# Cross-attention with layer-normed projections, residual addition and output layer norm

A Trainium2 kernel in raw Bass, and a series of changes to it. Each change is traced through the code, then its result is given.

The kernel projects text rows to queries and audio context to keys, layer-norms both, forms softmax scores, multiplies the probabilities by the context and a fused value-output weight, adds a residual and layer-norms the result. The fp32 operands of the projection, score, context and output products are cut into a high and a low part, and such a product is the sum of three matmuls over those parts. Batch 0 has its own set-up code on every engine; the middle batches run in a `Fori` loop and the last batch is written out. PSUM is split into `A = bank[0:4]` and `B = bank[4:8]`, which the tensor engine rewrites many times and the scalar and vector engines read. Counted semaphores, awaited as `done(b, per_batch, i)` or by a plain count, are all that orders one engine against another.

## The inputs

The reference program's inputs, by name, type and shape:

~~~text
x: float32 [16, 512, 512]
ctx_768: float32 [16, 512, 384]
L0_xattn_W_text: float32 [512, 512]
L0_xattn_b_text: float32 [512]
L0_xattn_W_audio: float32 [384, 512]
L0_xattn_b_audio: float32 [512]
L0_xattn_W_out: float32 [512, 512]
L0_xattn_b_out: float32 [512]
L0_xattn_g1: float32 [512]
L0_xattn_beta1: float32 [512]
L0_xattn_g2: float32 [512]
L0_xattn_beta2: float32 [512]
L0_xattn_g_out: float32 [512]
L0_xattn_beta_out: float32 [512]
~~~

## The kernel

This version passes the check below. Parts that the changes do not touch are left out, as marked.

~~~python
import concourse.bass as bass
from concourse import mybir
from contextlib import ExitStack
def cross_attention(nc, x_rows, x_cols, ctx_rows, ctx_cols, w_text, b_text, b_text_col, w_audio, w_audio_t, b_audio, b_audio_col,
                    w_out, b_out, g1, beta1, g2, beta2, g_out, beta_out, out):
    f32 = mybir.dt.float32
    f32r = mybir.dt.float32r
    ALU = mybir.AluOpType
    ACT = mybir.ActivationFunctionType
    AX = mybir.AxisListType
    P = 128
    BATCHES, _, ROWS_H = x_rows.shape
    H = w_out.shape[1]
    D = w_audio.shape[0]
    T = ROWS_H // H
    L = T * P
    KH = H // P
    KD = D // P
    assert T == 4 and KH == 4 and L == 512
    SCALE = float(H) ** -0.5
    EPS = 1e-5
    DMA = 16
    def done(b, per_batch, i):
        return b * per_batch + (i + 1)
    ctx = ExitStack()
    with ctx:
        def sb(name, shape, dt=f32):
            return ctx.enter_context(nc.sbuf_tensor(name, shape, dt))
        def sem(name):
            return ctx.enter_context(nc.semaphore(name))
# ... lines 31 to 42 left out
        MINUS_HALF, EPSILON, ZERO, ONE = range(4)
# ... lines 44 to 63 left out
        bank = [ctx.enter_context(nc.psum_tensor(f"bank{i}", [P, 512], f32)) for i in range(8)]
        A, B = bank[0:4], bank[4:8]
# ... lines 66 to 130 left out
        def _(sp):
            def load_xT(b):
                sp.dma_start(xT_in[:, :, :], x_cols[b, :, :]
                             .rearrange("p (c l) -> p c l", c=KH)).then_inc(s_xTin, DMA)
            def load_cT(b):
                sp.dma_start(cT_in[:, :, :], ctx_cols[b, :, :]
                             .rearrange("p (c l) -> p c l", c=KD)).then_inc(s_cTin, DMA)
            def load_c(b):
                sp.dma_start(c_in[:, :, :], ctx_rows[b, :, :]
                             .rearrange("p (t d) -> p t d", t=T)).then_inc(s_cin, DMA)
            def load_x(b, t):
                sp.dma_start(y[:, t, :], x_rows[b, :, t * H:(t + 1) * H]).then_inc(s_xin[t], DMA)
            def store(b, t):
                sp.dma_start(out[b, :, t * H:(t + 1) * H], y[:, t, :]).then_inc(s_stored[t], DMA)
            for inp, src, w, w_src, landed, w_landed, chunks in (
                    (xT_in, x_cols, wt_in, w_text, s_xT0, s_wt, KH),
                    (cT_in, ctx_cols, wa_in, w_audio, s_cT0, s_wa, KD)):
                for c in range(chunks):
                    sp.dma_start(w[:, c, :], w_src[c * P:(c + 1) * P, :]).then_inc(w_landed[c], DMA)
                    sp.dma_start(inp[:, c, :], src[0, :, c * L:(c + 1) * L]).then_inc(landed[c], DMA)
            sp.wait_ge(s_cTlo, KD)
            load_cT(1)
# ... lines 153 to 157 left out
            for t in range(T):
                load_x(0, t)
            def step(b, next2=True):
                if next2:
                    sp.wait_ge(s_xTlo, done(b + 1, KH, KH - 1))
# ... lines 163 to 167 left out
                for t in range(T + 1):
# ... lines 169 to 171 left out
                    if t:
                        sp.wait_ge(s_stored[t - 1], DMA * (b + 1))
                        load_x(b + 1, t - 1)
            def last_stores(b):
                for t in (1, 2, 3, 0):
                    if t:
                        sp.wait_ge(s_yout_last, t)
                    else:
                        sp.wait_ge(s_yout, done(b, T, 0))
                    store(b, t)
# ... lines 182 to 186 left out
            for t in range(T):
                sp.wait_ge(s_stored[t], DMA * BATCHES)
        @block.tensor
        def _(pe):
            def product(psum, pairs, chunks, before_chunk=lambda k: None, after_chunk=lambda k: None):
                for k in range(chunks):
                    before_chunk(k)
                    for n, (l, r) in enumerate(pairs):
                        last = nc.tensor.matmul(psum, l(k), r(k), start=(k == 0 and n == 0),
                                                stop=(k == chunks - 1 and n == len(pairs) - 1))
                    if k < chunks - 1:
                        after_chunk(k)
                return last
            def halves(t, left_hi, left_lo, right_hi, right_lo):
                rows = slice(t * P, (t + 1) * P)
                lh, ll = (lambda k: left_hi[:, k, rows]), (lambda k: left_lo[:, k, rows])
                rh, rl = (lambda k: right_hi[:, k, :]), (lambda k: right_lo[:, k, :])
                return [(lh, rh), (lh, rl), (ll, rh)]
            def tile_product(t, left_hi, left_lo, right_hi, right_lo, chunks, psum, before_chunk=lambda k: None):
                return product(psum, halves(t, left_hi, left_lo, right_hi, right_lo), chunks, before_chunk)
            def project_as_cut(side, banks, in_hi_made, in_lo_made, w_hi_made, w_lo_made):
                for k in range(side.chunks):
                    for n in range(3):
                        if n == 0:
                            pe.wait_ge(in_hi_made, k + 1)
                            pe.wait_ge(w_hi_made, k + 1)
                        elif n == 1:
                            pe.wait_ge(in_lo_made, k + 1)
                            pe.wait_ge(w_lo_made, k + 1)
                        for c in range(KH):
                            l, r = halves(c, side.w_hi, side.w_lo, side.in_hi, side.in_lo)[n]
                            last = nc.tensor.matmul(banks[c][:, :], l(k), r(k), start=(k == 0 and n == 0),
                                                    stop=(k == side.chunks - 1 and n == 2))
                            if k == side.chunks - 1 and n == 2:
                                last.then_inc(side.product_made, 1)
            def project(side, c, after_chunk=lambda k: None):
                product(B[c][:, :], halves(c, side.w_hi, side.w_lo, side.in_hi, side.in_lo), side.chunks,
                        after_chunk=after_chunk).then_inc(side.product_made, 1)
            def project_audio(b, reused=True):
                pe.wait_ge(s_cTlo, done(b, KD, KD - 1))
                for c in range(KH):
                    if reused:
                        pe.wait_ge(s_y, done(b - 2, T, c))
                    elif c == 0:
                        pe.wait_ge(s_wvlo, KD)
                    project(audio, c)
            def project_text(b, c, after_chunk=lambda k: None):
                pe.wait_ge(s_xTlo, done(b, KH, KH - 1))
                pe.wait_ge(audio.biased, done(b, KH, c))
                project(text, c, after_chunk)
            def sum_partitions(side, b, bank, last_reader):
                pe.wait_ge(*last_reader)
                pe.wait_ge(side.fold_made, done(b, 2, 1))
                nc.tensor.matmul(bank[:, 0:L // 32], same_of_32[:, :], side.folded[:, :], start=True,
                                 stop=True).then_inc(side.summed, 1)
            def spread(side, b, bank):
                pe.wait_ge(side.diag_made, done(b, 2, 1))
                for diag in (diag_hi, diag_lo):
                    last = nc.tensor.matmul(bank[:, :], ones[:, :], diag[:, :, :].rearrange("p t i -> p (t i)"),
                                            start=(diag is diag_hi), stop=(diag is diag_lo))
                last.then_inc(side.spread, 1)
            def set_up_product(k, left, psum, ready):
                last = nc.tensor.matmul(psum, left, wo_in[:, k, :], start=(k == 0), stop=(k == KH - 1))
                if k == KH - 1:
                    last.then_inc(ready, 1)
            def first_scores():
                pe.wait_ge(s_res, 1)
                for k in range(KH):
                    pe.wait_ge(audio.lo_made, k + 1)
                    pe.wait_ge(text.lo_made, k + 1)
                    for t in range(T):
                        for n, (l, r) in enumerate(halves(t, qT_hi, qT_lo, kT_hi, kT_lo)):
                            last = nc.tensor.matmul(A[t][:, :], l(k), r(k), start=(k == 0 and n == 0),
                                                    stop=(k == KH - 1 and n == 2))
                        if k == KH - 1:
                            last.then_inc(s_smm, 1)
            def scores(b, after_tile=lambda t: None):
                pe.wait_ge(text.lo_made, done(b, KH, 0))
                def chunk(k):
                    pe.wait_ge(audio.lo_made, done(b, KH, k))
                    if k:
                        pe.wait_ge(text.lo_made, done(b, KH, k))
                for t in range(T):
                    tile_product(t, qT_hi, qT_lo, kT_hi, kT_lo, KH, A[t][:, :],
                                 chunk if t == 0 else lambda k: None).then_inc(s_smm, 1)
                    after_tile(t)
            def transpose_probs(b, t, j, bank):
                return nc.tensor.transpose(bank[:, t * P:(t + 1) * P], work[:, t, j * P:(j + 1) * P], ident[:, :])
            def probs_t(b):
                pe.wait_ge(s_exp, done(b, T, T - 1))
                for j in range(T):
                    for t in range(T):
                        last = transpose_probs(b, t, j, A[j])
                    last.then_inc(s_ptr, 1)
            def probs_t_of_tile(b, t):
                pe.wait_ge(s_y, done(b - 1, T, T - 1))
                pe.wait_ge(s_exp, done(b, T, t))
                for j in range(T):
                    last = transpose_probs(b, t, j, B[j])
                    if t == T - 1:
                        last.then_inc(s_ptr, 1)
            def probs_ctx(b, i, by_tile=False, after_chunk=lambda k: None):
                pe.wait_ge(s_clo, done(b, T, T - 1))
                def chunk(j):
                    if by_tile or j == 0:
                        pe.wait_ge(s_plo, done(b, T, j if by_tile else T - 1))
                d = slice(i * P, (i + 1) * P)
                ch, cl = (lambda j: c_hi[:, j, d]), (lambda j: c_lo[:, j, d])
                ph, pl = (lambda j: pT_hi[:, j, :]), (lambda j: pT_lo[:, j, :])
                product(A[i][:, :], [(ch, ph), (cl, ph), (ch, pl)], T, chunk, after_chunk).then_inc(s_pcmm, 1)
            def output(b, tiles, next1=True):
                def chunk(k):
                    pe.wait_ge(s_pclo, done(b, KD, k))
                for t in tiles:
                    if next1:
                        pe.wait_ge(text.biased, done(b + 1, KH, t))
                    else:
                        pe.wait_ge(s_plo, done(b, T, T - 1))
                    tile_product(t, pcT_hi, pcT_lo, wv_hi, wv_lo, KD, B[t][:, :],
                                 chunk if t == 0 else lambda k: None).then_inc(s_omm, 1)
            project_as_cut(text, B, s_xThi, s_xTlo, s_wthi, s_wtlo)
            project_as_cut(audio, A, s_cThi, s_cTlo, s_wahi, s_walo)
            pe.wait_ge(s_waT, DMA)
            pe.wait_ge(s_wo, DMA)
            sum_partitions(text, 0, B[3], (text.biased, KH))
            for i in range(KD):
                pe.wait_ge(text.biased, i + 1)
                for k in range(KH):
                    set_up_product(k, waT_in[:, k, i * P:(i + 1) * P], B[i][:, :], s_wvmm)
                    if (i, k) == (1, 0):
                        pe.wait_ge(s_ones, 1)
                        spread(text, 0, B[3])
                    elif (i, k) == (1, 3):
                        sum_partitions(audio, 0, A[3], (audio.biased, KH))
                    elif (i, k) == (2, 3):
                        spread(audio, 0, A[3])
            pe.wait_ge(s_bacols, 1)
            for k in range(KH):
                set_up_product(k, ba_cols[:, k, 0:P], A[0][:, :], s_resmm)
            pe.wait_ge(s_const, 5)
            def step(b, first=False):
                if first:
                    first_scores()
                else:
                    scores(b)
                project_audio(b + 1, reused=not first)
                probs_t(b)
                project_text(b + 1, 0)
                project_text(b + 1, 1)
                sum_partitions(audio, b + 1, A[3], (s_plo, done(b, T, T - 1)))
                project_text(b + 1, 2)
# ... lines 338 to 344 left out
            def last_step(b):
                scores(b, lambda t: t > 1 and probs_t_of_tile(b, t - 2))
                probs_t_of_tile(b, T - 2)
                probs_t_of_tile(b, T - 1)
                for i in range(KD):
                    probs_ctx(b, i, by_tile=True)
                output(b, range(T), next1=False)
            step(0, first=True)
            with pe.Fori(1, BATCHES - 1) as b:
                step(b)
            last_step(BATCHES - 1)
        @block.scalar
        def _(act):
            def cut_xT(b, chunks):
                if 0 in chunks:
                    act.wait_ge(s_xTin, DMA * b)
                for c in chunks:
                    nc.scalar.activation(xT_hi[:, c, :], xT_in[:, c, :], ACT.Copy).then_inc(s_xThi, 1)
            def cut_cT(b):
                act.wait_ge(s_cTin, DMA * b)
                for c in range(KD):
                    nc.scalar.activation(cT_hi[:, c, :], cT_in[:, c, :], ACT.Copy).then_inc(s_cThi, 1)
            def first_hi(side, w, w_hi, w_col, landed, hi_made, w_hi_made):
                for c in range(side.chunks):
                    act.wait_ge(landed[c], DMA)
                    nc.scalar.activation(side.in_hi[:, c, :], side.inT[:, c, :], ACT.Copy).then_inc(hi_made, 1)
                    act.wait_ge(s_wmean, 2 * (w_col + c) + 2)
                    nc.scalar.activation(w_hi[:, c, :], w[:, c, :], ACT.Identity,
                                         bias=w_mean[:, w_col + c:w_col + c + 1]).then_inc(w_hi_made, 1)
            def cut_c(b):
                act.wait_ge(s_cin, DMA * (b + 1))
                for t in range(T):
                    nc.scalar.activation(c_hi[:, t, :], c_in[:, t, :], ACT.Copy).then_inc(s_chi, 1)
            def first_bias_and_squares(side, banks, squares):
                for c in range(KH + 1):
                    if c < KH:
                        act.wait_ge(side.product_made, c + 1)
                        nc.scalar.activation(side.raw[:, c, :], banks[c][:, :], ACT.Identity,
                                             bias=bias_cols[:, side.bias, c:c + 1]).then_inc(side.biased, 1)
                    if c:
                        square(side, 0, (c - 1,), squares, first=True)
            def square(side, b, chunks, squares=squares, first=False):
                if side is text and 0 in chunks and not first:
                    act.wait_ge(audio.fold_made, done(b, 2, 1))
                for c in chunks:
                    act.wait_ge(side.biased, done(b, KH, c))
                    nc.scalar.activation(squares[:, c, :], side.raw[:, c, :], ACT.Square).then_inc(side.squared, 1)
            def variance(side, b, bank):
                act.wait_ge(side.summed, done(b, 1, 0))
                for g in range(4):
                    group = slice(32 * g, 32 * g + 32)
                    nc.scalar.activation(side.var[group, :],
                                         bank[group, 0:L // 32].rearrange("p (t g) -> p g t", g=4)[:, g, :],
                                         ACT.Identity, scale=1.0 / H,
                                         bias=consts[group, EPSILON, 0:1]).then_inc(side.var_made, 1)
            def cut_rstd(side, b):
                act.wait_ge(side.rstd_made, done(b, 1, 0))
                nc.scalar.activation(side.rstd_hi[:, :], side.rstd[:, :], ACT.Copy).then_inc(side.rstd_hi_made, 1)
            def affine_chunk(side, b, c):
                act.wait_ge(side.normed, done(b, KH, c))
                nc.scalar.activation(side.raw[:, c, :], side.raw[:, c, :], ACT.Identity,
                                     scale=cols[:, side.g, c:c + 1],
                                     bias=cols[:, side.beta, c:c + 1]).then_inc(side.affine, 1)
            def cut_chunk(side, b, c):
                act.wait_ge(side.affine, done(b, KH, c))
                nc.scalar.activation(side.hi[:, c, :], side.raw[:, c, :], ACT.Copy).then_inc(side.hi_made, 1)
            def affine(side, b, chunks=range(KH + 1)):
                for c in chunks:
                    if c < KH:
                        affine_chunk(side, b, c)
                    if c:
                        cut_chunk(side, b, c - 1)
            def exps(b, tiles):
                for t in tiles:
                    act.wait_ge(s_sbias, done(b, T, t))
                    nc.scalar.activation(work[:, t, :], A[t][:, :], ACT.Exp, scale=SCALE,
                                         bias=s_bias[:, t:t + 1],
                                         accum_out=p_sum[:, t:t + 1]).then_inc(s_exp, 1)
            def probs_hi(b, banks):
                for j in range(T):
                    act.wait_ge(s_ptr, done(b, T, j))
                    nc.scalar.activation(pT_hi[:, j, :], banks[j][:, :], ACT.Copy).then_inc(s_phi, 1)
            def probs_ctx_hi(b, i):
                act.wait_ge(s_pcmm, done(b, KD, i))
                nc.scalar.activation(pcT_hi[:, i, :], A[i][:, :], ACT.Copy).then_inc(s_pchi, 1)
            def norm_y(b, tiles=range(T), by_tile=False):
                for t in tiles:
                    if by_tile or t == 0:
                        act.wait_ge(s_ybias, done(b, 1, t))
                    nc.scalar.activation(y[:, t, :], y[:, t, :], ACT.Identity, scale=y_rstd[:, t:t + 1],
                                         bias=y_bias[:, t:t + 1]).then_inc(s_yn, 1)
            first_hi(text, wt_in, wt_hi, 0, s_xT0, s_xThi, s_wthi)
            first_hi(audio, wa_in, wa_hi, KH + 2, s_cT0, s_cThi, s_wahi)
            act.wait_ge(s_wtlo, KH)
            act.wait_ge(s_bcent, 2)
            first_bias_and_squares(text, B, squares)
            act.wait_ge(s_walo, KD)
            act.wait_ge(s_xTlo, KH)
            act.wait_ge(s_const, 4)
            variance(text, 0, B[3])
            first_bias_and_squares(audio, A, audio_squares0)
            cut_rstd(text, 0)
            for c in range(KH):
                affine_chunk(text, 0, c)
                if c == 1:
                    variance(audio, 0, A[3])
                if c == 2:
                    cut_rstd(audio, 0)
                cut_chunk(text, 0, c)
            affine(audio, 0)
            for i in range(KD):
                act.wait_ge(s_wvmm, i + 1)
                nc.scalar.activation(wv_hi[:, i, :], B[i][:, :], ACT.Copy).then_inc(s_wvhi, 1)
            cut_xT(1, range(KH))
            def step(b, first=False, next1=True, next2=True):
                if next1:
                    if not first:
                        act.wait_ge(s_omm, done(b - 1, T, T - 1))
                    cut_cT(b + 1)
                if not next1:
                    cut_c(b)
                exps(b, (0,) if next1 else (0, 1))
                if not first:
                    norm_y(b - 1, (0, 1))
                exps(b, (1,) if next1 else (2,))
                if not first:
                    norm_y(b - 1, (2, 3))
                exps(b, (2, 3) if next1 else (3,))
# ... lines 473 to 503 left out
        def _(dve):
            def f(ap):
                return ap.bitcast(f32)
            def row_mean(row, col, landed, landed_at):
                dve.wait_ge(landed, landed_at)
                nc.vector.reduce_sum(w_mean[:, col:col + 1], row, AX.X).then_inc(s_wmean, 1)
                dve.wait_ge(s_wmean, 2 * col + 1)
                nc.vector.tensor_scalar(w_mean[:, col:col + 1], w_mean[:, col:col + 1], -1.0 / H, None,
                                        ALU.mult).then_inc(s_wmean, 1)
            def first_lo(side, w, w_col, w_landed, hi_made, lo_made, w_hi_made, w_lo_made):
                for c in range(side.chunks):
                    col = w_col + c
                    row_mean(w[:, c, :], col, w_landed[c], DMA)
                    dve.wait_ge(hi_made, c + 1)
                    nc.vector.tensor_tensor(side.in_lo[:, c, :], side.inT[:, c, :], f(side.in_hi[:, c, :]),
                                            ALU.subtract).then_inc(lo_made, 1)
                    dve.wait_ge(w_hi_made, c + 1)
                    nc.vector.scalar_tensor_tensor(out=side.w_lo[:, c, :], in0=w[:, c, :],
                                                   scalar=w_mean[:, col:col + 1],
                                                   in1=f(side.w_hi[:, c, :]), op0=ALU.add,
                                                   op1=ALU.subtract).then_inc(w_lo_made, 1)
            def centre_bias(side, row, column, col):
                row_mean(row, col, s_brows, 2 * DMA)
                dve.wait_ge(s_wmean, 2 * col + 2)
                nc.vector.tensor_scalar(bias_cols[:, side.bias, :], cols[:, column, :], w_mean[:, col:col + 1], None,
                                        ALU.add).then_inc(s_bcent, 1)
            def cut_xT(b, chunks):
                for c in chunks:
                    dve.wait_ge(s_xThi, done(b, KH, c))
                    nc.vector.tensor_tensor(xT_lo[:, c, :], xT_in[:, c, :], f(xT_hi[:, c, :]),
                                            ALU.subtract).then_inc(s_xTlo, 1)
            def cut_cT(b):
                for c in range(KD):
                    dve.wait_ge(s_cThi, done(b, KD, c))
                    nc.vector.tensor_tensor(cT_lo[:, c, :], cT_in[:, c, :], f(cT_hi[:, c, :]),
                                            ALU.subtract).then_inc(s_cTlo, 1)
            def cut_c(b, t):
                dve.wait_ge(s_chi, done(b, T, t))
                nc.vector.tensor_tensor(c_lo[:, t, :], c_in[:, t, :], f(c_hi[:, t, :]),
                                        ALU.subtract).then_inc(s_clo, 1)
            def add_bias(side, b, chunks, banks=B):
                for c in chunks:
                    dve.wait_ge(side.product_made, done(b, KH, c))
                    nc.vector.tensor_scalar(side.raw[:, c, :], banks[c][:, :],
                                            bias_cols[:, side.bias, c:c + 1], None,
                                            ALU.add).then_inc(side.biased, 1)
            def add_audio_squares0():
                for c in range(1, KH):
                    dve.wait_ge(audio.squared, c + 1)
                    if c > 1:
                        dve.wait_ge(audio.added, c - 1)
                    nc.vector.tensor_tensor(audio_squares0[:, 0, :], audio_squares0[:, 0, :], audio_squares0[:, c, :],
                                            ALU.add).then_inc(audio.added, 1)
            def fold(side, b, squares=squares):
                u32 = mybir.dt.uint32
                dve.wait_ge(side.added, done(b, KH - 1, KH - 2))
                nc.vector.transpose(squares[:, 1, :].bitcast(u32), squares[:, 0, :].bitcast(u32)).then_inc(side.fold_made, 1)
                dve.wait_ge(side.fold_made, done(b, 2, 0))
                nc.vector.reduce_sum(side.folded[:, :], squares[:, 1, :].rearrange("p (n i) -> p n i", i=32),
                                     AX.X).then_inc(side.fold_made, 1)
            def diagonals(side, b):
                for diag, column, made in ((diag_hi, side.rstd, side.rstd_made), (diag_lo, side.rstd_lo, side.rstd_lo_made)):
                    dve.wait_ge(made, done(b, 1, 0))
                    nc.vector.tensor_tensor(diag[:, :, :],
                                            ident[:, :].rearrange("p (o i) -> p o i", o=1).broadcast_to([P, T, P]),
                                            column[:, :].rearrange("p (t o) -> p t o", o=1).broadcast_to([P, T, P]),
                                            ALU.mult).then_inc(side.diag_made, 1)
            def norm(side, b, c, bank=A[3]):
                if c == 0:
                    dve.wait_ge(side.spread, done(b, 1, 0))
                nc.vector.tensor_tensor(side.raw[:, c, :], side.raw[:, c, :], bank[:, :],
                                        ALU.mult).then_inc(side.normed, 1)
            def cut(side, b, c):
                dve.wait_ge(side.hi_made, done(b, KH, c))
                nc.vector.tensor_tensor(side.lo[:, c, :], side.raw[:, c, :], f(side.hi[:, c, :]),
                                        ALU.subtract).then_inc(side.lo_made, 1)
            def score_max(b, t):
                dve.wait_ge(s_smm, done(b, T, t))
                nc.vector.reduce_max(s_max[:, t:t + 1], A[t][:, :], AX.X).then_inc(s_smax, 1)
                dve.wait_ge(s_smax, done(b, T, t))
                nc.vector.tensor_scalar(s_bias[:, t:t + 1], s_max[:, t:t + 1], -SCALE, None,
                                        ALU.mult).then_inc(s_sbias, 1)
            def inverse_sums(b):
                dve.wait_ge(s_exp, done(b, T, T - 1))
                nc.vector.reciprocal(p_inv[:, :], p_sum[:, :]).then_inc(s_pinv, 1)
            def probs_lo(b, banks):
                for j in range(T):
                    dve.wait_ge(s_phi, done(b, T, j))
                    nc.vector.tensor_tensor(pT_lo[:, j, :], banks[j][:, :], f(pT_hi[:, j, :]),
                                            ALU.subtract).then_inc(s_plo, 1)
            def probs_ctx_lo(b, i):
                dve.wait_ge(s_pchi, done(b, KD, i))
                nc.vector.tensor_tensor(pcT_lo[:, i, :], A[i][:, :], f(pcT_hi[:, i, :]),
                                        ALU.subtract).then_inc(s_pclo, 1)
            def scale_and_shift(b, t):
                dve.wait_ge(s_yn, done(b, T, t))
                nc.vector.tensor_tensor(y[:, t, :], y[:, t, :], go_row[:, :], ALU.mult).then_inc(s_yg_last, 1)
                dve.wait_ge(s_yg_last, t)
                nc.vector.tensor_tensor(y[:, t, :], y[:, t, :], be_row[:, :], ALU.add).then_inc(s_yout_last, 1)
            def output_rows(b, t):
                if t == 0:
                    dve.wait_ge(s_pinv, done(b, 1, 0))
                dve.wait_ge(s_xres, done(b, T, t))
                dve.wait_ge(s_omm, done(b, T, t))
                nc.vector.scalar_tensor_tensor(out=y[:, t, :], in0=B[t][:, :], scalar=p_inv[:, t:t + 1],
                                               in1=y[:, t, :], op0=ALU.mult, op1=ALU.add).then_inc(s_y, 1)
                dve.wait_ge(s_y, done(b, T, t))
                nc.vector.bn_stats(y_bn[:, t, :], y[:, t, :]).then_inc(s_ybn, 1)
                dve.wait_ge(s_walo, 1)
                dve.wait_ge(s_ybn, done(b, T, t))
                nc.vector.bn_aggr(y_mv[:, t, :], y_bn[:, t, :]).then_inc(s_ymv, 1)
            dve.wait_ge(s_const, 4)
            nc.vector.tensor_copy(ones[:, :], consts[:, ONE, 0:1].broadcast_to([P, P])).then_inc(s_ones, 1)
            dve.wait_ge(s_const, 5)
            same = same_of_32[:, :].rearrange("p (g i) -> p g i", i=32)
            nc.vector.reduce_sum(same[:, 0, :], ident[:, :].rearrange("p (g i) -> p i g", i=32),
                                 AX.X).then_inc(s_same, 1)
            dve.wait_ge(s_same, 1)
            nc.vector.tensor_copy(same[:, 1:4, :], same[:, 0:1, :].broadcast_to([P, 3, 32])).then_inc(s_same, 1)
            dve.wait_ge(s_same, 2)
            first_lo(text, wt_in, 0, s_wt, s_xThi, s_xTlo, s_wthi, s_wtlo)
            dve.wait_ge(s_cols, 6 * DMA)
            centre_bias(text, bt_row, BT, KH)
            centre_bias(audio, ba_row, BA, KH + 1)
            nc.vector.tensor_copy(ba_cols, cols[:, BA, :].rearrange("p (c o) -> p c o", o=1)
                                  .broadcast_to([P, KH, P])).then_inc(s_bacols, 1)
            first_lo(audio, wa_in, KH + 2, s_wa, s_cThi, s_cTlo, s_wahi, s_walo)
            fold(text, 0)
            diagonals(text, 0)
            for c in range(KH):
                norm(text, 0, c, B[3])
            add_audio_squares0()
            fold(audio, 0, audio_squares0)
            diagonals(audio, 0)
            norm(audio, 0, 0)
            norm(audio, 0, 1)
            cut(audio, 0, 0)
            norm(audio, 0, 2)
            cut(audio, 0, 1)
            norm(audio, 0, 3)
            dve.wait_ge(s_rows, 3 * DMA)
            dve.wait_ge(s_resmm, 1)
            nc.vector.tensor_tensor(res_row[:, :], A[0][:, :], res_row[:, :], ALU.add).then_inc(s_res, 1)
            cut(audio, 0, 2)
            cut(audio, 0, 3)
            for i in range(KD):
                dve.wait_ge(s_wvhi, i + 1)
                nc.vector.tensor_tensor(wv_lo[:, i, :], B[i][:, :], f(wv_hi[:, i, :]),
                                        ALU.subtract).then_inc(s_wvlo, 1)
            cut_xT(1, range(KH))
            def step(b, first=False, next1=True):
                if first:
                    cut_cT(b + 1)
                score_max(b, 0)
                if next1 and not first:
                    cut_cT(b + 1)
                    cut_xT(b + 1, (0, 1))
                score_max(b, 1)
                if next1 and not first:
                    cut_xT(b + 1, (2, 3))
                elif not next1:
                    for t in range(T):
# ... lines 666 to 719 left out
        def _(pool):
# ... lines 721 to 726 left out
            for row, v in ((ba_row, b_audio), (bt_row, b_text)):
                pool.dma_start(row, v.rearrange("(a h) -> a h", a=1).partition_broadcast(P)).then_inc(s_brows, DMA)
            for i, v in enumerate((g1, beta1, g2, beta2, b_audio_col, b_text_col)):
                pool.dma_start(cols[:, i, :], v).then_inc(s_cols, DMA)
            pool.dma_start(waT_in, w_audio_t.rearrange("(c p) d -> p c d", p=P)).then_inc(s_waT, DMA)
            pool.dma_start(wo_in, w_out.rearrange("(c p) h -> p c h", p=P)).then_inc(s_wo, DMA)
            for row, v in ((res_row, b_out), (go_row, g_out), (be_row, beta_out)):
                pool.dma_start(row[:, :], v.rearrange("(a h) -> a h", a=1).partition_broadcast(P)).then_inc(s_rows, DMA)
            def add_squares(side, b):
                for c in range(1, KH):
                    pool.wait_ge(side.squared, done(b, KH, c))
                    if c > 1:
                        pool.wait_ge(side.added, done(b, KH - 1, c - 2))
                    nc.gpsimd.tensor_tensor(squares[:, 0, :], squares[:, 0, :], squares[:, c, :],
                                            ALU.add).then_inc(side.added, 1)
            def inverse_deviation(side, b):
                pool.wait_ge(side.var_made, done(b, 4, 3))
                nc.gpsimd.tensor_tensor(side.rstd[:, :], side.var[:, :], consts[:, MINUS_HALF, :],
                                        ALU.pow).then_inc(side.rstd_made, 1)
                pool.wait_ge(side.rstd_hi_made, done(b, 1, 0))
                nc.gpsimd.tensor_tensor(side.rstd_lo[:, :], side.rstd[:, :], side.rstd_hi[:, :].bitcast(f32),
                                        ALU.subtract).then_inc(side.rstd_lo_made, 1)
            def add_residual(b):
                for t in range(T):
                    pool.wait_ge(s_xin[t], DMA * (b + 1))
                    nc.gpsimd.tensor_tensor(y[:, t, :], y[:, t, :], res_row[:, :], ALU.add).then_inc(s_xres, 1)
            def norms(b, n, t):
                nc.gpsimd.tensor_tensor(y_var[:, t], y_mv[:, t, 1], consts[:, EPSILON, t], ALU.add).then_inc(s_yvar, 1)
                pool.wait_ge(s_yvar, done(b, 1, n))
                nc.gpsimd.tensor_tensor(y_rstd[:, t], y_var[:, t], consts[:, MINUS_HALF, t],
                                        ALU.pow).then_inc(s_yrs, 1)
                pool.wait_ge(s_yrs, done(b, 1, n))
                nc.gpsimd.tensor_tensor(y_mr[:, t], y_mv[:, t, 0], y_rstd[:, t], ALU.mult).then_inc(s_ymr, 1)
                pool.wait_ge(s_ymr, done(b, 1, n))
                nc.gpsimd.tensor_tensor(y_bias[:, t], consts[:, ZERO, t], y_mr[:, t],
                                        ALU.subtract).then_inc(s_ybias, 1)
            def scale_and_shift(b, t):
                pool.wait_ge(s_yn, done(b, T, t))
                nc.gpsimd.tensor_tensor(y[:, t, :], y[:, t, :], go_row[:, :], ALU.mult).then_inc(s_yg, 1)
                pool.wait_ge(s_yg, done(b, T, t))
                nc.gpsimd.tensor_tensor(y[:, t, :], y[:, t, :], be_row[:, :], ALU.add).then_inc(s_yout, 1)
            def finish(b):
                pool.wait_ge(s_ymv, done(b, T, T - 1))
                norms(b, 0, slice(0, T))
                for t in range(T):
                    scale_and_shift(b, t)
            def finish_last(b):
                for t in range(T):
                    pool.wait_ge(s_ymv, done(b, T, t))
                    norms(b, t, slice(t, t + 1))
                scale_and_shift(b, 0)
            pool.wait_ge(s_const, 5)
            add_squares(text, 0)
            inverse_deviation(text, 0)
            for c in range(KH):
                if c == 2:
                    inverse_deviation(audio, 0)
                pool.wait_ge(text.hi_made, c + 1)
                nc.gpsimd.tensor_tensor(qT_lo[:, c, :], q_raw[:, c, :], qT_hi[:, c, :].bitcast(f32),
                                        ALU.subtract).then_inc(text.lo_made, 1)
            pool.wait_ge(s_res, 1)
            def step(b, first=False, next1=True):
                if not first:
                    finish(b - 1)
                if next1:
                    add_squares(audio, b + 1)
                    inverse_deviation(audio, b + 1)
                    add_squares(text, b + 1)
                    inverse_deviation(text, b + 1)
                add_residual(b)
            step(0, first=True)
            with pool.Fori(1, BATCHES - 1) as b:
                step(b)
            step(BATCHES - 1, next1=False)
            finish_last(BATCHES - 1)
def kernel(**inputs):
# ... lines 803 to 806 left out
    P = 128
    x = _np.asarray(inputs["x"])
    c = _np.asarray(inputs["ctx_768"])
    def rows(a):
        n, r, d = a.shape
        return a.reshape(n, P, (r // P) * d)
    def columns(a):
        n, r, d = a.shape
        return a.reshape(n, P, r // P, d // P, P).transpose(0, 4, 3, 2, 1).reshape(n, P, (d // P) * r)
    def column(v):
        return v.reshape(-1, P).T
# ... lines 818 to 828 left out
    for name, a in given.items():
        a = _np.ascontiguousarray(a)
        arrays[f"in_{name}"] = a
        aps[name] = nc.dram_tensor(f"in_{name}", a.shape, _mybir.dt.from_np(a.dtype), kind="ExternalInput").ap()
    n, r, d = x.shape
    aps["out"] = nc.dram_tensor("out_rows", (n, P, (r // P) * d), _mybir.dt.float32, kind="ExternalOutput").ap()
# ... lines 835 to 838 left out
~~~

## The check

Each version is built for the chip and then run in the instruction-level simulator with its race detector on. The run must end, and the outputs must be finite and agree with the reference within bounds. A version can fail by a data race (a PSUM bank conflict among them), a semaphore race, a deadlock, NaN or inf, wrong values, a read of memory that it has not written, or a refusal by the build. The simulator fills memory that was never written with NaN and refuses most reads of bytes that still belong to an earlier tile.

## Change 1, to the kernel above

~~~diff
--- before.py
+++ after.py
@@ -308,15 +308,16 @@
             project_as_cut(audio, A, s_cThi, s_cTlo, s_wahi, s_walo)
             pe.wait_ge(s_waT, DMA)
             pe.wait_ge(s_wo, DMA)
-            sum_partitions(text, 0, B[3], (text.biased, KH))
             for i in range(KD):
                 pe.wait_ge(text.biased, i + 1)
                 for k in range(KH):
                     set_up_product(k, waT_in[:, k, i * P:(i + 1) * P], B[i][:, :], s_wvmm)
-                    if (i, k) == (1, 0):
+                    if (i, k) == (0, 0):
+                        sum_partitions(text, 0, B[3], (text.biased, KH))
+                    elif (i, k) == (1, 0):
                         pe.wait_ge(s_ones, 1)
                         spread(text, 0, B[3])
-                    elif (i, k) == (1, 3):
+                    elif (i, k) == (2, 0):
                         sum_partitions(audio, 0, A[3], (audio.biased, KH))
                     elif (i, k) == (2, 3):
                         spread(audio, 0, A[3])
@@ -364,25 +365,22 @@
                 act.wait_ge(s_cTin, DMA * b)
                 for c in range(KD):
                     nc.scalar.activation(cT_hi[:, c, :], cT_in[:, c, :], ACT.Copy).then_inc(s_cThi, 1)
-            def first_hi(side, w, w_hi, w_col, landed, hi_made, w_hi_made):
-                for c in range(side.chunks):
-                    act.wait_ge(landed[c], DMA)
-                    nc.scalar.activation(side.in_hi[:, c, :], side.inT[:, c, :], ACT.Copy).then_inc(hi_made, 1)
-                    act.wait_ge(s_wmean, 2 * (w_col + c) + 2)
-                    nc.scalar.activation(w_hi[:, c, :], w[:, c, :], ACT.Identity,
-                                         bias=w_mean[:, w_col + c:w_col + c + 1]).then_inc(w_hi_made, 1)
+            def first_hi(side, c, w, w_hi, w_col, landed, hi_made, w_hi_made):
+                act.wait_ge(landed[c], DMA)
+                nc.scalar.activation(side.in_hi[:, c, :], side.inT[:, c, :], ACT.Copy).then_inc(hi_made, 1)
+                act.wait_ge(s_wmean, 2 * (w_col + c) + 2)
+                nc.scalar.activation(w_hi[:, c, :], w[:, c, :], ACT.Identity,
+                                     bias=w_mean[:, w_col + c:w_col + c + 1]).then_inc(w_hi_made, 1)
             def cut_c(b):
                 act.wait_ge(s_cin, DMA * (b + 1))
                 for t in range(T):
                     nc.scalar.activation(c_hi[:, t, :], c_in[:, t, :], ACT.Copy).then_inc(s_chi, 1)
-            def first_bias_and_squares(side, banks, squares):
-                for c in range(KH + 1):
-                    if c < KH:
-                        act.wait_ge(side.product_made, c + 1)
-                        nc.scalar.activation(side.raw[:, c, :], banks[c][:, :], ACT.Identity,
-                                             bias=bias_cols[:, side.bias, c:c + 1]).then_inc(side.biased, 1)
-                    if c:
-                        square(side, 0, (c - 1,), squares, first=True)
+            def first_bias(side, c, banks):
+                act.wait_ge(side.product_made, c + 1)
+                nc.scalar.activation(side.raw[:, c, :], banks[c][:, :], ACT.Identity,
+                                     bias=bias_cols[:, side.bias, c:c + 1]).then_inc(side.biased, 1)
+            def first_square(side, c, squares):
+                square(side, 0, (c,), squares, first=True)
             def square(side, b, chunks, squares=squares, first=False):
                 if side is text and 0 in chunks and not first:
                     act.wait_ge(audio.fold_made, done(b, 2, 1))
@@ -433,25 +431,51 @@
                         act.wait_ge(s_ybias, done(b, 1, t))
                     nc.scalar.activation(y[:, t, :], y[:, t, :], ACT.Identity, scale=y_rstd[:, t:t + 1],
                                          bias=y_bias[:, t:t + 1]).then_inc(s_yn, 1)
-            first_hi(text, wt_in, wt_hi, 0, s_xT0, s_xThi, s_wthi)
-            first_hi(audio, wa_in, wa_hi, KH + 2, s_cT0, s_cThi, s_wahi)
+            def first_audio_hi(c):
+                first_hi(audio, c, wa_in, wa_hi, KH + 2, s_cT0, s_cThi, s_wahi)
+            for c in range(KH):
+                first_hi(text, c, wt_in, wt_hi, 0, s_xT0, s_xThi, s_wthi)
+            first_audio_hi(0)
             act.wait_ge(s_wtlo, KH)
             act.wait_ge(s_bcent, 2)
-            first_bias_and_squares(text, B, squares)
+            first_bias(text, 0, B)
+            first_bias(text, 1, B)
+            first_square(text, 0, squares)
+            first_audio_hi(1)
+            first_bias(text, 2, B)
+            first_square(text, 1, squares)
+            first_bias(text, 3, B)
+            first_audio_hi(2)
+            first_square(text, 2, squares)
+            first_square(text, 3, squares)
             act.wait_ge(s_walo, KD)
             act.wait_ge(s_xTlo, KH)
             act.wait_ge(s_const, 4)
+            first_bias(audio, 0, A)
+            first_bias(audio, 1, A)
             variance(text, 0, B[3])
-            first_bias_and_squares(audio, A, audio_squares0)
+            first_square(audio, 0, audio_squares0)
+            first_bias(audio, 2, A)
             cut_rstd(text, 0)
-            for c in range(KH):
-                affine_chunk(text, 0, c)
-                if c == 1:
-                    variance(audio, 0, A[3])
-                if c == 2:
-                    cut_rstd(audio, 0)
-                cut_chunk(text, 0, c)
-            affine(audio, 0)
+            first_square(audio, 1, audio_squares0)
+            first_bias(audio, 3, A)
+            first_square(audio, 2, audio_squares0)
+            first_square(audio, 3, audio_squares0)
+            affine_chunk(text, 0, 0)
+            affine_chunk(text, 0, 1)
+            cut_chunk(text, 0, 0)
+            variance(audio, 0, A[3])
+            affine_chunk(text, 0, 2)
+            cut_rstd(audio, 0)
+            cut_chunk(text, 0, 1)
+            affine_chunk(text, 0, 3)
+            cut_chunk(text, 0, 2)
+            affine_chunk(audio, 0, 0)
+            cut_chunk(audio, 0, 0)
+            cut_chunk(text, 0, 3)
+            for c in range(1, KH):
+                affine_chunk(audio, 0, c)
+                cut_chunk(audio, 0, c)
             for i in range(KD):
                 act.wait_ge(s_wvmm, i + 1)
                 nc.scalar.activation(wv_hi[:, i, :], B[i][:, :], ACT.Copy).then_inc(s_wvhi, 1)
@@ -779,7 +803,7 @@
             add_squares(text, 0)
             inverse_deviation(text, 0)
             for c in range(KH):
-                if c == 2:
+                if c == 1:
                     inverse_deviation(audio, 0)
                 pool.wait_ge(text.hi_made, c + 1)
                 nc.gpsimd.tensor_tensor(qT_lo[:, c, :], q_raw[:, c, :], qT_hi[:, c, :].bitcast(f32),
~~~

The change interleaves the first batch's text and audio steps on the scalar engine, moves both first `sum_partitions` calls later among the `set_up_product` matmuls, and runs `inverse_deviation(audio, 0)` one chunk earlier. Two things are to be checked: whether the waits of the four engines still form no cycle in the new order, and whether `A[3]` and `B[3]` are rewritten only after their last readers.

The three `first_audio_hi` calls wait for `s_wmean` 14, 16 and 18. The vector engine's audio `first_lo` produces the first behind its text and bias work and each later one behind the previous chunk's `s_cThi` and `s_wahi`, so none needs later scalar work. All text squares precede `variance(text, 0, B[3])`, so Pool's adds, `fold(text, 0)` and `sum_partitions` supply `text.summed`. All audio squares precede the first `affine_chunk`, so the vector engine passes its text norms and reaches `audio.fold_made` 2 for the call at `(2, 0)`. `cut_rstd(audio, 0)` needs Pool at `c == 1`, which has awaited `text.hi_made` only up to 1, given earlier by `cut_chunk(text, 0, 0)`. `cut(audio, 0, 1)` finds `audio.hi_made` 2 before chunk 3 is normed. The waits form no cycle.

`B[3]` is rewritten after `text.biased` 4, then after `text.diag_made` 2, which follows `text.var_made` 4. Any later writer stands behind `spread(audio, 0, A[3])`, whose `audio.diag_made` follows the text norms. `A[3]` is rewritten after `audio.biased` 4, then `audio.diag_made` 2; `first_scores` awaits `s_res`, incremented behind `norm(audio, 0, 3)` on the vector engine's FIFO queue. Each rewrite follows its readers.

Verdict: it passes the check.

Result: the version passed the check.

## Change 2, on top of change 1

This one passes the check and is taken as given; a later change starts from it.

~~~diff
--- before.py
+++ after.py
@@ -250,16 +250,22 @@
                 if k == KH - 1:
                     last.then_inc(ready, 1)
             def first_scores():
-                pe.wait_ge(s_res, 1)
+                def tile(t, k):
+                    for n, (l, r) in enumerate(halves(t, qT_hi, qT_lo, kT_hi, kT_lo)):
+                        last = nc.tensor.matmul(A[t][:, :], l(k), r(k), start=(k == 0 and n == 0),
+                                                stop=(k == KH - 1 and n == 2))
+                    if k == KH - 1:
+                        last.then_inc(s_smm, 1)
                 for k in range(KH):
                     pe.wait_ge(audio.lo_made, k + 1)
                     pe.wait_ge(text.lo_made, k + 1)
-                    for t in range(T):
-                        for n, (l, r) in enumerate(halves(t, qT_hi, qT_lo, kT_hi, kT_lo)):
-                            last = nc.tensor.matmul(A[t][:, :], l(k), r(k), start=(k == 0 and n == 0),
-                                                    stop=(k == KH - 1 and n == 2))
-                        if k == KH - 1:
-                            last.then_inc(s_smm, 1)
+                    for t in (1, 2, 0) if k == 0 else range(T):
+                        if (k, t) == (0, 0):
+                            pe.wait_ge(s_res, 1)
+                        elif (k, t) == (1, T - 1):
+                            pe.wait_ge(audio.normed, KH)
+                            tile(t, 0)
+                        tile(t, k)
             def scores(b, after_tile=lambda t: None):
                 pe.wait_ge(text.lo_made, done(b, KH, 0))
                 def chunk(k):
@@ -654,20 +660,22 @@
             first_lo(audio, wa_in, KH + 2, s_wa, s_cThi, s_cTlo, s_wahi, s_walo)
             fold(text, 0)
             diagonals(text, 0)
-            for c in range(KH):
-                norm(text, 0, c, B[3])
             add_audio_squares0()
             fold(audio, 0, audio_squares0)
+            norm(text, 0, 0, B[3])
+            norm(text, 0, 1, B[3])
+            norm(text, 0, 2, B[3])
             diagonals(audio, 0)
+            norm(text, 0, 3, B[3])
             norm(audio, 0, 0)
             norm(audio, 0, 1)
             cut(audio, 0, 0)
             norm(audio, 0, 2)
-            cut(audio, 0, 1)
-            norm(audio, 0, 3)
             dve.wait_ge(s_rows, 3 * DMA)
             dve.wait_ge(s_resmm, 1)
             nc.vector.tensor_tensor(res_row[:, :], A[0][:, :], res_row[:, :], ALU.add).then_inc(s_res, 1)
+            cut(audio, 0, 1)
+            norm(audio, 0, 3)
             cut(audio, 0, 2)
             cut(audio, 0, 3)
             for i in range(KD):
@@ -802,9 +810,8 @@
             pool.wait_ge(s_const, 5)
             add_squares(text, 0)
             inverse_deviation(text, 0)
+            inverse_deviation(audio, 0)
             for c in range(KH):
-                if c == 1:
-                    inverse_deviation(audio, 0)
                 pool.wait_ge(text.hi_made, c + 1)
                 nc.gpsimd.tensor_tensor(qT_lo[:, c, :], q_raw[:, c, :], qT_hi[:, c, :].bitcast(f32),
                                         ALU.subtract).then_inc(text.lo_made, 1)
~~~

## Change 3, on top of change 2

~~~diff
--- before.py
+++ after.py
@@ -314,16 +314,15 @@
             project_as_cut(audio, A, s_cThi, s_cTlo, s_wahi, s_walo)
             pe.wait_ge(s_waT, DMA)
             pe.wait_ge(s_wo, DMA)
+            sum_partitions(text, 0, B[3], (text.biased, KH))
             for i in range(KD):
                 pe.wait_ge(text.biased, i + 1)
                 for k in range(KH):
                     set_up_product(k, waT_in[:, k, i * P:(i + 1) * P], B[i][:, :], s_wvmm)
-                    if (i, k) == (0, 0):
-                        sum_partitions(text, 0, B[3], (text.biased, KH))
-                    elif (i, k) == (1, 0):
+                    if (i, k) == (1, 0):
                         pe.wait_ge(s_ones, 1)
                         spread(text, 0, B[3])
-                    elif (i, k) == (2, 0):
+                    elif (i, k) == (1, 3):
                         sum_partitions(audio, 0, A[3], (audio.biased, KH))
                     elif (i, k) == (2, 3):
                         spread(audio, 0, A[3])
@@ -467,21 +466,24 @@
             first_bias(audio, 3, A)
             first_square(audio, 2, audio_squares0)
             first_square(audio, 3, audio_squares0)
+            variance(audio, 0, A[3])
             affine_chunk(text, 0, 0)
             affine_chunk(text, 0, 1)
+            cut_rstd(audio, 0)
             cut_chunk(text, 0, 0)
-            variance(audio, 0, A[3])
+            cut_chunk(text, 0, 1)
             affine_chunk(text, 0, 2)
-            cut_rstd(audio, 0)
-            cut_chunk(text, 0, 1)
-            affine_chunk(text, 0, 3)
-            cut_chunk(text, 0, 2)
             affine_chunk(audio, 0, 0)
             cut_chunk(audio, 0, 0)
+            affine_chunk(audio, 0, 1)
+            cut_chunk(audio, 0, 1)
+            cut_chunk(text, 0, 2)
+            affine_chunk(audio, 0, 2)
+            cut_chunk(audio, 0, 2)
+            affine_chunk(text, 0, 3)
             cut_chunk(text, 0, 3)
-            for c in range(1, KH):
-                affine_chunk(audio, 0, c)
-                cut_chunk(audio, 0, c)
+            affine_chunk(audio, 0, 3)
+            cut_chunk(audio, 0, 3)
             for i in range(KD):
                 act.wait_ge(s_wvmm, i + 1)
                 nc.scalar.activation(wv_hi[:, i, :], B[i][:, :], ACT.Copy).then_inc(s_wvhi, 1)
~~~

The change moves both first `sum_partitions` calls earlier on the tensor engine and reorders the scalar engine's first-batch `variance`, `cut_rstd`, `affine_chunk` and `cut_chunk` calls. Two things are to be checked: whether `variance(audio, 0, A[3])` ahead of every text `affine_chunk` can get its `audio.summed`, and whether each `affine_chunk` awaits a `normed` count that the vector engine reaches without needing later scalar work.

`variance(audio, 0, A[3])` waits for `audio.summed` 1, incremented at `(1, 3)`. That call needs `audio.biased` 4 and `audio.fold_made` 2. The scalar engine has already issued all audio biases and squares, and the vector engine runs `add_audio_squares0` and `fold(audio, 0, audio_squares0)` before any text norm. On the tensor engine, `(1, 3)` stands behind `spread(text, 0, B[3])`, which needs `text.diag_made` 2 and so the earlier `cut_rstd(text, 0)`. No text `affine_chunk` is required, so the wait is met.

Text affines 0, 1 and 2 await `text.normed` 3, reached before `diagonals(audio, 0)`. Those diagonals need `audio.rstd_lo_made`, which follows `cut_rstd(audio, 0)`; before that call the scalar engine awaits `text.normed` only up to 2. Text norm 3 and audio norms 0 and 1 then follow. Audio norm 2 stands behind `cut(audio, 0, 0)`, which needs `audio.hi_made` 1, given before `affine_chunk(audio, 0, 2)`. Audio norm 3 needs `s_resmm` from the tensor engine and `audio.hi_made` 2, given before `affine_chunk(audio, 0, 3)`. Every awaited count rests on earlier scalar work.

Verdict: it passes the check.

Result: the version passed the check.

## Change 4, on top of change 1

~~~diff
--- before.py
+++ after.py
@@ -250,11 +250,12 @@
                 if k == KH - 1:
                     last.then_inc(ready, 1)
             def first_scores():
-                pe.wait_ge(s_res, 1)
                 for k in range(KH):
                     pe.wait_ge(audio.lo_made, k + 1)
                     pe.wait_ge(text.lo_made, k + 1)
-                    for t in range(T):
+                    for t in (1, 2, 3, 0) if k == 0 else range(T):
+                        if k == t == 0:
+                            pe.wait_ge(s_res, 1)
                         for n, (l, r) in enumerate(halves(t, qT_hi, qT_lo, kT_hi, kT_lo)):
                             last = nc.tensor.matmul(A[t][:, :], l(k), r(k), start=(k == 0 and n == 0),
                                                     stop=(k == KH - 1 and n == 2))
@@ -461,21 +462,24 @@
             first_bias(audio, 3, A)
             first_square(audio, 2, audio_squares0)
             first_square(audio, 3, audio_squares0)
+            variance(audio, 0, A[3])
             affine_chunk(text, 0, 0)
             affine_chunk(text, 0, 1)
+            cut_rstd(audio, 0)
             cut_chunk(text, 0, 0)
-            variance(audio, 0, A[3])
+            cut_chunk(text, 0, 1)
             affine_chunk(text, 0, 2)
-            cut_rstd(audio, 0)
-            cut_chunk(text, 0, 1)
-            affine_chunk(text, 0, 3)
-            cut_chunk(text, 0, 2)
             affine_chunk(audio, 0, 0)
             cut_chunk(audio, 0, 0)
+            affine_chunk(audio, 0, 1)
+            cut_chunk(audio, 0, 1)
+            cut_chunk(text, 0, 2)
+            affine_chunk(audio, 0, 2)
+            cut_chunk(audio, 0, 2)
+            affine_chunk(text, 0, 3)
             cut_chunk(text, 0, 3)
-            for c in range(1, KH):
-                affine_chunk(audio, 0, c)
-                cut_chunk(audio, 0, c)
+            affine_chunk(audio, 0, 3)
+            cut_chunk(audio, 0, 3)
             for i in range(KD):
                 act.wait_ge(s_wvmm, i + 1)
                 nc.scalar.activation(wv_hi[:, i, :], B[i][:, :], ACT.Copy).then_inc(s_wvhi, 1)
@@ -654,20 +658,22 @@
             first_lo(audio, wa_in, KH + 2, s_wa, s_cThi, s_cTlo, s_wahi, s_walo)
             fold(text, 0)
             diagonals(text, 0)
-            for c in range(KH):
-                norm(text, 0, c, B[3])
             add_audio_squares0()
             fold(audio, 0, audio_squares0)
+            norm(text, 0, 0, B[3])
+            norm(text, 0, 1, B[3])
+            norm(text, 0, 2, B[3])
             diagonals(audio, 0)
+            norm(text, 0, 3, B[3])
             norm(audio, 0, 0)
             norm(audio, 0, 1)
             cut(audio, 0, 0)
             norm(audio, 0, 2)
-            cut(audio, 0, 1)
-            norm(audio, 0, 3)
             dve.wait_ge(s_rows, 3 * DMA)
             dve.wait_ge(s_resmm, 1)
             nc.vector.tensor_tensor(res_row[:, :], A[0][:, :], res_row[:, :], ALU.add).then_inc(s_res, 1)
+            cut(audio, 0, 1)
+            norm(audio, 0, 3)
             cut(audio, 0, 2)
             cut(audio, 0, 3)
             for i in range(KD):
@@ -802,9 +808,8 @@
             pool.wait_ge(s_const, 5)
             add_squares(text, 0)
             inverse_deviation(text, 0)
+            inverse_deviation(audio, 0)
             for c in range(KH):
-                if c == 1:
-                    inverse_deviation(audio, 0)
                 pool.wait_ge(text.hi_made, c + 1)
                 nc.gpsimd.tensor_tensor(qT_lo[:, c, :], q_raw[:, c, :], qT_hi[:, c, :].bitcast(f32),
                                         ALU.subtract).then_inc(text.lo_made, 1)
~~~

The change starts `first_scores` with tiles 1, 2 and 3, waits for `s_res` only before tile 0, and reorders first-batch scalar, vector and Pool work. Two things are to be checked: whether the new scalar order and the new vector order leave no cycle of waits, and whether every `norm(audio, 0, c)` has read `A[3]` before tile 3's first matmul writes it.

All four audio squares precede `variance(audio, 0, A[3])`, and the vector engine folds them before any text norm, so `(2, 0)` delivers `audio.summed`. Of the affines only text 0 and 1 precede `cut_rstd(audio, 0)`, and Pool makes `audio.rstd_made` without a `text.hi_made` wait. The vector engine then passes `diagonals(audio, 0)`. Audio norm 3 needs `s_resmm`, made before the scores, and `audio.hi_made` 2, given before the scalar engine awaits `audio.normed` 4. There is no cycle.

`first_scores` at `k == 0` waits for `audio.lo_made` 1 and `text.lo_made` 1, then runs tiles 1, 2 and 3; `pe.wait_ge(s_res, 1)` now stands only before tile 0. `audio.lo_made` 1 comes from `cut(audio, 0, 0)`. On the vector queue, audio norms 0 and 1 precede that cut, but `norm(audio, 0, 2)` and `norm(audio, 0, 3)` follow it, and `norm` reads `bank=A[3]` by default. Tile 3's first matmul writes `A[3]` with no wait on `audio.normed` 3 or 4. The read by norm 2, right behind the cut, is unordered against that write, and norm 3 is exposed as well: a race on `A[3]`.

Verdict: it fails with a data race.

Result: the version failed with a data race.

~~~text
PsumBankConflict: PSUM bank conflict (core 0): PE WRITE(bank3) and the earlier DVE READ(bank3) both use PSUM bank 3, partitions 0-31, and nothing orders them: the earlier instruction is DVE instruction #57 and engine PE is only synchronized with DVE instructions through #56. Two engines may not access one 2048-byte PSUM bank within the same 32-partition quadrant at the same time, reads included and whether or not their bytes overlap (here partitions 0-127 on DVE and 0-127 on PE): the bank is one single-ported RAM per partition and the hardware does not arbitrate. On trn2 the NEFF runs to completion and NRT reports TRAINIUM_NC_ERROR_TYPE_PSUM_COLLISION (NRT_EXEC_COMPLETED_WITH_ERR, code 1004), a colliding read can return corrupted data and a colliding Activation or DVE write is mostly dropped; measured for every pairing of a PE write, an Activation read or write and a DVE read or write in one block, clean across quadrants and across banks. Order the two with a semaphore wait, or put them on different banks. (neuron-cc's scheduler fences such pairs, in a pass concourse does not run; Tile serializes the accesses to each PSUM bank.)
[cut]
~~~

## Change 5, on top of change 1

~~~diff
--- before.py
+++ after.py
@@ -654,10 +654,12 @@
             first_lo(audio, wa_in, KH + 2, s_wa, s_cThi, s_cTlo, s_wahi, s_walo)
             fold(text, 0)
             diagonals(text, 0)
-            for c in range(KH):
-                norm(text, 0, c, B[3])
+            norm(text, 0, 0, B[3])
+            norm(text, 0, 1, B[3])
             add_audio_squares0()
             fold(audio, 0, audio_squares0)
+            norm(text, 0, 2, B[3])
+            norm(text, 0, 3, B[3])
             diagonals(audio, 0)
             norm(audio, 0, 0)
             norm(audio, 0, 1)
~~~

The change moves `norm` of text chunks 2 and 3 from before `add_audio_squares0` to after `fold(audio, 0, audio_squares0)` on the vector engine. Two things are to be checked: whether the scalar engine supplies every `audio.squared` count before it waits for `text.normed` of chunk 2, and whether `B[3]` still holds the text `spread` result when the two moved calls read it.

The scalar engine issues `first_square(audio, 0, audio_squares0)` through chunk 3 before `affine_chunk(text, 0, 0)`, so `audio.squared` 4 depends on no text norm. The vector engine gives `text.normed` 2, then adds and folds the squares, reaching `audio.fold_made` 2. On the scalar side, affines 0 and 1 use those two counts, and `variance(audio, 0, A[3])` gets `audio.summed` from the call at `(2, 0)`, which needs the fold and `audio.biased` 4. The vector engine meanwhile runs text norms 2 and 3 with no further wait, so `affine_chunk(text, 0, 2)` finds count 3. Pool at `c == 1` has needed `text.hi_made` only up to 1, given before that variance, so `cut_rstd(audio, 0)` proceeds too.

`spread(text, 0, B[3])` writes `B[3]` at `(1, 0)`. Up to `(2, 3)` the tensor engine's later writes go to `B[1]`, `B[2]` and `A[3]`. At `(2, 3)`, `spread(audio, 0, A[3])` waits for `audio.diag_made` 2, which `diagonals(audio, 0)` increments behind text norms 2 and 3 in the vector queue. Any later write of `B[3]` follows that wait, so both moved calls read the text spread.

Verdict: it passes the check.

Result: the version passed the check.
